# A change to a kernel

A Trainium2 kernel in raw Bass. Each change is traced through the code before it is run; then its result is given, and at the end why.

## The inputs

The reference program's inputs, by name, type and shape:

~~~text
x: float32 [32, 100, 128]
ctx_1024: float32 [32, 1444, 128]
mask_Bx1xSxS2_ik1: int32 [32, 1, 100, 1444]
mask_BxSxS2_ik1: int32 [32, 100, 1444]
mask_B_ik0: int32 [32]
g_xattn: float32 [4]
g_ffn: float32 [4]
L0_xattn_Wq: float32 [128, 128]
L0_xattn_bq: float32 [128]
L0_xattn_Wk: float32 [128, 128]
L0_xattn_bk: float32 [128]
L0_xattn_Wv: float32 [128, 128]
L0_xattn_bv: float32 [128]
L0_xattn_Wo: float32 [128, 128]
L0_xattn_bo: float32 [128]
L0_ffn_router_w: float32 [8, 128]
L0_ffn_rg: float32 [8, 128, 512]
L0_ffn_ru: float32 [8, 128, 512]
L0_ffn_rd: float32 [8, 512, 128]
L0_ffn_sg: float32 [128, 1024]
L0_ffn_su: float32 [128, 1024]
L0_ffn_sd: float32 [1024, 128]
L1_xattn_W_v: float32 [8, 8]
L1_xattn_W_o: float32 [128, 128]
L1_ffn_gw: float32 [128, 32]
L1_ffn_gb: float32 [32]
L1_ffn_w1: float32 [32, 128, 64]
L1_ffn_b1: float32 [32, 64]
L1_ffn_w3: float32 [32, 128, 64]
L1_ffn_b3: float32 [32, 64]
L1_ffn_w2: float32 [32, 64, 128]
L1_ffn_b2: float32 [32, 128]
L1_ffn_sw1: float32 [128, 128]
L1_ffn_sb1: float32 [128]
L1_ffn_sw3: float32 [128, 128]
L1_ffn_sb3: float32 [128]
L1_ffn_sw2: float32 [128, 128]
L1_ffn_sb2: float32 [128]
L2_xattn_Wq: float32 [128, 128]
L2_xattn_bq: float32 [128]
L2_xattn_Wk: float32 [128, 128]
L2_xattn_bk: float32 [128]
L2_xattn_Wv: float32 [128, 128]
L2_xattn_bv: float32 [128]
L2_xattn_ln_gamma: float32 [128]
L2_xattn_ln_beta: float32 [128]
L2_ffn_router_w: float32 [8, 128]
L2_ffn_gate_w: float32 [8, 352, 128]
L2_ffn_up_w: float32 [8, 352, 128]
L2_ffn_down_w: float32 [8, 128, 352]
L3_xattn_Wq: float32 [128, 128]
L3_xattn_Wk: float32 [128, 128]
L3_xattn_Wv: float32 [128, 128]
L3_xattn_Wo: float32 [128, 128]
L3_ffn_W_r: float32 [128, 128]
L3_ffn_W_k: float32 [128, 128]
L3_ffn_W_v: float32 [128, 128]
L3_ffn_mu_r: float32 [128]
L3_ffn_mu_k: float32 [128]
~~~

## The kernel

This version passes the check below. Parts that the changes do not touch are left out, as marked.

~~~python
import numpy as np
from contextlib import ExitStack
import concourse.bass as bass
from concourse import mybir
F32 = mybir.dt.float32
F32R = mybir.dt.float32r
BF16 = mybir.dt.bfloat16
I32 = mybir.dt.int32
ALU = mybir.AluOpType
ACT = mybir.ActivationFunctionType
AX = mybir.AxisListType
B = 32
S = 100
D = 128
# ... lines 15 to 17 left out
GROUPS = 4
HALF = HEADS // 2
KT = -(-KEYS // D)
LAST = KEYS - (KT - 1) * D
# ... lines 22 to 24 left out
BLK = 4
TOK = BLK * S
NBLK = B // BLK
FAR = -1.0e30
def bc(ap, axis, n):
    ap = ap.unsqueeze(axis)
    shape = list(ap.shape)
    shape[axis] = n
    return ap.broadcast_to(shape)
def needed(value):
    return not isinstance(value, int) or value > 0
# ... lines 36 to 39 left out
        self.nc, self.ctx, self.prefix, self.sems = nc, ctx, prefix, []
        ctx.callback(self.clear)
    def sb(self, name, shape, dt=F32):
        return self.ctx.enter_context(self.nc.sbuf_tensor(f"{self.prefix}_{name}", shape, dt))
    def ps(self, name, shape, dt=F32):
        return self.ctx.enter_context(self.nc.psum_tensor(f"{self.prefix}_{name}", shape, dt))
    def sem(self, name):
        self.sems.append(self.nc.alloc_semaphore(f"{self.prefix}_{name}"))
        return self.sems[-1]
# ... lines 49 to 51 left out
            def _(pool):
                self.nc.clear_and_free_semaphores(self.sems)
# ... lines 54 to 84 left out
        st = m.sb("stats", [S, B, 6])
        mean = m.sb("mean", [S, B])
        rstd = m.sb("rstd", [S, B])
        tmp = m.sb("tmp", [S, 4, B])
        xn = m.sb("xn", [S, 2, BLK, D])
        pt = [m.ps(f"pt{i}", [D, TOK]) for i in range(2)]
        dve_step = m.sem("dve_step")
        var_ready = m.sem("var_ready")
        root_ready = m.sem("root_ready")
        xn_ready = m.sem("xn_ready")
        turned = m.sem("turned")
        stored = m.sem("stored")
        block = ctx.enter_context(nc.Block())
# ... lines 98 to 100 left out
            def step(ins):
                steps[0] += 1
                ins.then_inc(dve_step, 1)
                dve.wait_ge(dve_step, steps[0])
# ... lines 105 to 118 left out
        def _(act):
            act.wait_ge(var_ready, 1)
            nc.scalar.activation(tmp[:, 3, :], tmp[:, 0, :], ACT.Sqrt).then_inc(root_ready, 1)
            with act.Fori(0, NBLK // 2) as n:
                for p in range(2):
                    act.wait_ge(turned, n * 2 * BLK + (p + 3) * BLK)
                    nc.scalar.activation(xnT[:, bass.ds((n * 2 + p) * TOK, TOK)], pt[p][:, :],
                                         ACT.Copy).then_inc(stored, 1)
# ... lines 127 to 139 left out
def attention_phase(nc, name, x, xnT, ident, w, dram, scale, gate, mask=None, lens=None):
    with ExitStack() as ctx:
        m = Memory(nc, ctx, name)
        sb, ps, sem = m.sb, m.ps, m.sem
# ... lines 144 to 171 left out
        NP = 4
# ... lines 173 to 206 left out
        weights_in = sem("weights_in")
# ... lines 208 to 222 left out
        dve_step = sem("dve_step")
# ... lines 224 to 229 left out
        block = ctx.enter_context(nc.Block())
# ... lines 231 to 510 left out
            def step(ins):
                steps["at"] += 1
                ins.then_inc(dve_step, 1)
                dve.wait_ge(dve_step, steps["at"])
# ... lines 515 to 673 left out
        def _(pe):
# ... lines 675 to 770 left out
            def concat_turn(b):
                to = ring("concat", b)
                pe.wait_ge(norm_ready, b + 1)
                pe.transpose(to[:, 0:S], concat[:, :], ident[0:S, 0:S]).then_inc(mx_full, 1)
# ... lines 775 to 824 left out
                    if u == V01_AT and b + 1 < B:
                        v_proj("v01", b + 1)
                    if u == V2_AT and b + 1 < B:
                        v_proj("v2", b + 1)
                    if u == K0_AT and b + 2 < B:
                        k_proj("k0", b + 2)
                    if u == K12_AT and b + 2 < B:
                        k_proj("k12", b + 2)
            pv_mm(B - 1, UNITS - 2)
            pv_mm(B - 1, UNITS - 1)
# ... lines 835 to 841 stand in the diff
Y_AT = LAG + 1
def ffn_phase(nc, name, x, ident, w, kind, gate, scratch):
    E = {"capacity": 8, "groups": 32, "first": 8}[kind]
    shared = {"capacity": 8, "groups": 1, "first": 0}[kind]
    routed = {"capacity": 32, "groups": 16, "first": 22}[kind]
    C = shared + routed
    NW = {"capacity": 8, "groups": 16, "first": 22}[kind]
    with ExitStack() as ctx:
        m = Memory(nc, ctx, name)
        sb, ps, sem = m.sb, m.ps, m.sem
        wg_lo, wg_hi = sb("wg_lo", [D, C, D], F32R), sb("wg_hi", [D, C, D], F32R)
        wu_lo, wu_hi = sb("wu_lo", [D, C, D], F32R), sb("wu_hi", [D, C, D], F32R)
        whole = sb("whole", [D, 2, 3, GROUP, D])
        wd_lo, wd_hi = sb("wd_lo", [D, C, D], F32R), sb("wd_hi", [D, C, D], F32R)
        router = sb("router", [D, E])
        before_ = sb("before", [S, S])
        lower = sb("lower", [S, 8, 8])
        rev = sb("rev", [S, E])
        PARTS = [(c, min(C, c + GROUP)) for c in range(0, C, GROUP)]
# ... lines 861 to 873 left out
        st = sb("stats", [S, B, 6])
        mean = sb("mean", [S, B])
        rstd = sb("rstd", [S, B])
        rms = sb("rms", [S, B])
        tmp = sb("tmp", [S, 4, B])
        xn = sb("xn", [S, BLK, D])
        xT = sb("xT", [D, TOK])
        xh, xl = sb("xh", [D, 2, TOK], F32R), sb("xl", [D, 2, TOK], F32R)
        prob = sb("prob", [S, BLK, E])
        expo = sb("expo", [S, BLK, E])
        masked = sb("masked", [S, BLK, E])
        hit = sb("hit", [S, BLK, E])
        key = sb("key", [S, BLK, E])
        chosen = sb("chosen", [S, BLK, E])
        weight = sb("weight", [S, BLK, E])
        col = sb("col", [S, 8, BLK])
        duel = sb("duel", [S, BLK, 8, 8])
        tie = sb("tie", [S, BLK, 8, 8])
        rank = sb("rank", [S, BLK, 8])
        pairs = sb("pairs", [S, BLK * 8, 6])
        group = sb("group", [S, BLK, 8])
        seen = sb("seen", [S, BLK + 1, 8])
        ones = sb("ones", [S, S])
        wT = sb("wT", [E, 2, TOK])
        wb = sb("wb", [D, 2, NW, TOK])
        NH = 4
        gs = sb("gs", [D, 2, TOK])
        hb = sb("hb", [D, NH + C % 2, TOK])
        hh, hl = sb("hh", [D, 2, TOK], F32R), sb("hl", [D, 2, TOK], F32R)
        yT = sb("yT", [D, TOK])
        p_g = [ps(f"g{i}", [D, 512]) for i in range(2)]
        p_u = [ps(f"u{i}", [D, 512]) for i in range(2)]
        p_y = ps("y", [D, 512])
        p_t = ps("t", [D, 512])
        p_r = ps("r", [D, 512])
        p_w = ps("w", [D, 512])
        passed = sem("passed_sp")
        weights_in = sem("weights_in")
        part_in = [sem(f"part_in{i}") for i in range(2)]
        rounded, w_split, xh_ready, xl_ready = sem("rounded"), sem("w_split"), sem("xh_ready"), sem("xl_ready")
        dve_step = sem("dve_step")
        var_ready, root_ready = sem("var_ready"), sem("root_ready")
        xn_ready, xn_turned, xT_ready = sem("xn_ready"), sem("xn_turned"), sem("xT_ready")
        logits_ready, shifted_ready, expo_ready = sem("logits_ready"), sem("shifted_ready"), sem("expo_ready")
        chosen_ready, place_ready, weight_ready = sem("chosen_ready"), sem("place_ready"), sem("weight_ready")
        w_turned, wT_ready, wT_out, wb_in = sem("w_turned"), sem("wT_ready"), sem("wT_out"), sem("wb_in")
        gu_ready, silu_ready, h_ready, hw_ready, down_done = (sem("gu_ready"), sem("silu_ready"), sem("h_ready"),
                                                             sem("hw_ready"), sem("down_done"))
        hh_ready, hl_ready = sem("hh_ready"), sem("hl_ready")
        yT_ready, y_turned, x_done = sem("yT_ready"), sem("y_turned"), sem("x_done")
        block = ctx.enter_context(nc.Block())
# ... lines 925 to 968 left out
            def part_load(p):
                c0, c1 = PARTS[p]
                if needed(3 * (p - 1)):
                    sp.wait_ge(w_split, 3 * (p - 1))
                for k, key_ in enumerate(("wg", "wu", "wd")):
                    sp.dma_start(whole[:, p % 2, k, 0:c1 - c0, :], w[key_][:, c0:c1, :]).then_inc(part_in[p % 2], 16)
# ... lines 975 to 1040 left out
            def round_weights(p):
                act.wait_ge(part_in[p % 2], 48 * (p // 2 + 1))
                c0, c1 = PARTS[p]
                act.activation(wg_hi[:, c0:c1, :], whole[:, p % 2, 0, 0:c1 - c0, :], ACT.Copy).then_inc(rounded, 1)
                act.activation(wu_hi[:, c0:c1, :], whole[:, p % 2, 1, 0:c1 - c0, :], ACT.Copy).then_inc(rounded, 1)
                act.activation(wd_hi[:, c0:c1, :], whole[:, p % 2, 2, 0:c1 - c0, :], ACT.Copy).then_inc(rounded, 1)
# ... lines 1047 to 1054 left out
            def result(n):
                act.wait_ge(down_done, C * num(n) + C)
                if needed(num(n)):
                    act.wait_ge(y_turned, num(n))
                act.activation(yT[:, :], p_y[:, 0:TOK], ACT.Identity, bias=bshared[:, 0:1] if biased else 0.0).then_inc(yT_ready, 1)
            def silu(n, c):
                act.wait_ge(gu_ready, C * num(n) + c + 1)
                if needed(C * num(n) + (c - 1 if c >= 2 else 0)):
                    act.wait_ge(h_ready, C * num(n) + (c - 1 if c >= 2 else 0))
                act.activation(gs[:, c % 2, :], p_g[c % 2][:, 0:TOK], ACT.Silu,
                               bias=bg[:, c:c + 1] if biased else 0.0).then_inc(silu_ready, 1)
# ... lines 1066 to 1090 left out
            def step(ins):
                steps["at"] += 1
                ins.then_inc(dve_step, 1)
                dve.wait_ge(dve_step, steps["loop"] + steps["at"])
# ... lines 1095 to 1207 left out
            def split_weights(p):
                c0, c1 = PARTS[p]
                for k, (low, upper) in enumerate(((wg_lo, wg_hi), (wu_lo, wu_hi), (wd_lo, wd_hi))):
                    dve.wait_ge(rounded, 3 * p + k + 1)
                    nc.vector.tensor_tensor(low[:, c0:c1, :], whole[:, p % 2, k, 0:c1 - c0, :],
                                            upper[:, c0:c1, :].bitcast(F32), ALU.subtract).then_inc(w_split, 1)
# ... lines 1214 to 1227 left out
            def hidden_low(n, c):
                dve.wait_ge(hh_ready, C * num(n) + c + 1)
                nc.vector.tensor_tensor(hl[:, half(n, c), :], hb[:, slot(n, c), :], hh[:, half(n, c), :].bitcast(F32),
                                        ALU.subtract).then_inc(hl_ready, 1)
# ... lines 1232 to 1267 left out
        def _(pe):
            pe.wait_ge(weights_in, LOADED)
            def prepare(n, part):
                if part == 0:
                    for j in range(BLK):
                        pe.wait_ge(xn_ready, BLK * num(n) + j + 1)
                        ins = pe.transpose(p_t[:, j * S:(j + 1) * S], xn[:, j, :], ident[0:S, 0:S])
                    ins.then_inc(xn_turned, 1)
                if part == 1:
                    pe.wait_ge(xT_ready, num(n) + 1)
# ... lines 1278 to 1282 left out
                    ins.then_inc(logits_ready, 1)
                if part == 2 and kind == "capacity":
                    pe.wait_ge(chosen_ready, num(n) + 1)
                    place = p_r[0:S, 256:256 + BLK * E]
                    pe.matmul(place, before_[:, :], chosen[:, :, :].rearrange("p b e -> p (b e)"), start=True, stop=False)
                    pe.matmul(place, ones[:, :], seen[:, 0:BLK, :].rearrange("p b e -> p (b e)"), start=False,
                              stop=True).then_inc(place_ready, 1)
# ... lines 1290 to 1298 left out
            def product(out_, hi, lo, upper, lower_, start=True, stop=True):
                pe.matmul(out_, lo, upper, start=start, stop=False)
                pe.matmul(out_, hi, lower_, start=False, stop=False)
                return pe.matmul(out_, hi, upper, start=False, stop=stop)
            def gate_up(n, c):
                if c == 0:
                    pe.wait_ge(xl_ready, num(n) + 1)
                if opening(n) and c % GROUP == 0:
                    pe.wait_ge(w_split, 3 * (c // GROUP) + 3)
                before = C * num(n) + (c - 1 if c >= 2 else 0)
                if needed(before):
                    pe.wait_ge(silu_ready, before)
                product(p_g[c % 2][:, 0:TOK], wg_hi[:, c, :], wg_lo[:, c, :], xh[:, par(n), :], xl[:, par(n), :])
                if needed(before):
                    pe.wait_ge(h_ready, before)
                product(p_u[c % 2][:, 0:TOK], wu_hi[:, c, :], wu_lo[:, c, :], xh[:, par(n), :], xl[:, par(n), :]).then_inc(gu_ready, 1)
            def down(n, c):
                if c == 0:
                    if needed(num(n)):
                        pe.wait_ge(yT_ready, num(n))
                if c == 1 and biased:
                    pe.matmul(p_y[:, 0:TOK], bd[:, :], wT[:, par(n), :], start=False, stop=False)
                pe.wait_ge(hl_ready, C * num(n) + c + 1)
                product(p_y[:, 0:TOK], wd_hi[:, c, :], wd_lo[:, c, :], hh[:, half(n, c), :], hl[:, half(n, c), :],
                        start=(c == 0), stop=(c == C - 1)).then_inc(down_done, 1)
            def y_turn(n, last):
                pe.wait_ge(yT_ready, num(n) + 1)
                pe.wait_ge(wT_ready, num(n) + (1 if last else 2))
                for j in range(BLK):
                    ins = pe.transpose(p_w[0:S, j * D:(j + 1) * D], yT[:, j * S:(j + 1) * S], ident[:, :])
                ins.then_inc(y_turned, 1)
            def iteration(n, more):
                for c in range(C):
# ... lines 1332 to 1334 left out
                        prepare(nxt(n, 1), AT["pe"].index(c))
                    gate_up(n, c)
                    if c >= LAG or not opening(n):
                        down(*earlier(n, c, LAG))
                if not more:
                    for c in range(C - LAG, C):
                        down(n, c)
                    y_turn(n, True)
            def prologue(n):
# ... lines 1344 to 1349 stand in the diff
        m = Memory(nc, ctx, name)
        sb, ps, sem = m.sb, m.ps, m.sem
        wq, wkT, wv = sb("wq", [D, D]), sb("wkT", [D, D]), sb("wv", [D, D])
        bq, bk, bv = sb("bq", [D, 1]), sb("bk", [D, 1]), sb("bv", [S, D])
        gamma, beta = sb("gamma", [S, D]), sb("beta", [S, D])
        loads = [(wq[:, :], w["wq"]), (wkT[:, :], w["wkT"]), (wv[:, :], w["wv"]), (bq[:, :], w["bq"]), (bk[:, :], w["bk"]),
                 (bv[:, :], w["bv"].partition_broadcast(S)), (gamma[:, :], w["gamma"].partition_broadcast(S)),
                 (beta[:, :], w["beta"].partition_broadcast(S))]
        LOADED = 16 * len(loads)
        ctxT = sb("ctxT", [D, 2, KEYS])
# ... lines 1360 to 1375 left out
        st = sb("stats", [S, B, 6])
        mean, rstd, tmp = sb("mean", [S, B]), sb("rstd", [S, B]), sb("tmp", [S, 4, B])
        p_s = [ps(f"scores{i}", [S, 512]) for i in range(NCH)]
        p_t = [ps(f"turned{i}", [D, 512]) for i in range(2)]
# ... lines 1380 to 1383 left out
        weights_in = sem("weights_in")
# ... lines 1385 to 1390 left out
        turned, turned_out, pv_done, oT_ready = sem("turned"), sem("turned_out"), sem("pv_done"), sem("oT_ready")
        wv_done, con_ready, dve_step = sem("wv_done"), sem("con_ready"), sem("dve_step")
        var_ready, root_ready = sem("var_ready"), sem("root_ready")
        normed, scaled, shifted = sem("normed"), sem("scaled"), sem("shifted")
        block = ctx.enter_context(nc.Block())
# ... lines 1396 to 1406 left out
        def _(sp):
            for dst, src in loads:
                sp.dma_start(dst, src).then_inc(weights_in, 16)
# ... lines 1410 to 1500 left out
            def step(ins):
                steps["at"] += 1
                ins.then_inc(dve_step, 1)
                dve.wait_ge(dve_step, steps["loop"] + steps["at"])
# ... lines 1505 to 1662 left out
def channel_mix_phase(nc, name, x, xnT, ident, w, gate):
    with ExitStack() as ctx:
        m = Memory(nc, ctx, name)
        sb, ps, sem = m.sb, m.ps, m.sem
# ... lines 1667 to 1677 left out
        p_y = [ps(f"y{i}", [S, 512]) for i in range(2)]
        weights_in = sem("weights_in")
        rest_ready, old_ready, mix_ready = sem("rest_ready"), sem("old_ready"), sem("mix_ready")
        rk_done, gate_ready, pos_ready, act_ready = sem("rk_done"), sem("gate_ready"), sem("pos_ready"), sem("act_ready")
        v_done, y_ready, turned, x_done, zeroed = sem("v_done"), sem("y_ready"), sem("turned"), sem("x_done"), sem("zeroed")
        block = ctx.enter_context(nc.Block())
# ... lines 1684 to 1692 left out
        def _(sp):
            for dst, src in loads:
                sp.dma_start(dst, src).then_inc(weights_in, 16)
        @block.gpsimd
        def _(pool):
            pool.memset(old[:, :, :, :, 0:1], 0.0).then_inc(zeroed, 1)
            pool.wait_ge(weights_in, 16 * len(loads))
            pool.tensor_scalar(rest[:, :], mu[:, :], -1.0, 1.0, ALU.mult, ALU.add).then_inc(rest_ready, 1)
# ... lines 1701 to 1738 left out
            def product(n):
                dve.wait_ge(gate_ready, num(n) + 1)
                dve.wait_ge(v_done, num(n) + 1)
                if needed(num(n) - 1):
                    dve.wait_ge(turned, num(n) - 1)
                nc.vector.tensor_tensor(y[:, par(n), :], p_v[par(n)][:, 0:TOK], gated[:, par(n), :], ALU.mult).then_inc(y_ready, 1)
# ... lines 1745 to 1764 left out
        def _(pe):
# ... lines 1766 to 1772 left out
            def value(n):
# ... lines 1774 to 1776 left out
                pe.matmul(p_v[par(n)][:, 0:TOK], wv[:, :], pos[:, par(n), :], start=True, stop=True).then_inc(v_done, 1)
            def turn(n):
                pe.wait_ge(y_ready, num(n) + 1)
                if needed(num(n) - 1):
                    pe.wait_ge(x_done, num(n) - 1)
                for j in range(BLK):
                    ins = pe.transpose(p_y[par(n)][:, j * D:(j + 1) * D], y[:, par(n), j * S:(j + 1) * S], ident[:, :])
                ins.then_inc(turned, 1)
            pe.wait_ge(weights_in, 16 * len(loads))
# ... lines 1786 to 1800 left out
def setup_phase(nc, A, x, ident, gates):
    with ExitStack() as ctx:
# ... lines 1803 to 1806 left out
        block = ctx.enter_context(nc.Block())
        @block.sync
        def _(sp):
            sp.dma_start(x[:, :, :], A["x"]).then_inc(loaded, 16)
            sp.dma_start(ident[:, :], A["ident"]).then_inc(loaded, 16)
            sp.dma_start(g[:, :], A["gates"].partition_broadcast(D)).then_inc(loaded, 16)
            sp.wait_ge(loaded, 48)
        @block.scalar
        def _(act):
            act.wait_ge(loaded, 48)
            nc.scalar.activation(gates[:, :], g[:, :], ACT.Tanh).then_inc(done, 1)
def store_phase(nc, x, out):
    with ExitStack() as ctx:
        stored = ctx.enter_context(nc.semaphore("x_stored"))
        block = ctx.enter_context(nc.Block())
        @block.sync
        def _(sp):
            sp.dma_start(out, x[:, :, :]).then_inc(stored, 16)
            sp.wait_ge(stored, 16)
def flamingo_kernel(nc, A, out):
    with ExitStack() as ctx:
        x = ctx.enter_context(nc.sbuf_tensor("x_res", [S, B, D], F32))
        ident = ctx.enter_context(nc.sbuf_tensor("ident", [D, D], F32))
        gates = ctx.enter_context(nc.sbuf_tensor("gates", [D, 8], F32))
        setup_phase(nc, A, x, ident, gates)
        dram = {"ctxT": A["ctxT"]}
        with nc.sbuf_tensor("xnT_a0", [D, B * S], F32) as xnT:
            layernorm_transposed(nc, "ln_a0", x, xnT, ident)
            w = {k: A["a0_" + k] for k in ("wq", "wk", "wv", "wo", "bq", "bk", "bv", "bo")} | {"blk": A["blk"]}
            attention_phase(nc, "a0", x, xnT, ident, w, dram, DK ** -0.5, gates[0:S, 0:1])
        scratch = [nc.dram_tensor(f"weights_by_token{i}", [32, TOK], F32, kind="Internal").ap() for i in range(2)]
        def ffn(name, kind, layer):
            keys = ("wg", "wu", "wd", "router") + (("bg", "bu", "bd", "bshared", "brouter") if kind == "groups" else ())
# ... lines 1840 to 1846 stand in the diff
            attention_phase(nc, "a1", x, xnT, ident, w, dram, D ** -0.5, gates[0:S, 1:2], mask=(A["mask1"], A["mask1T"]))
        ffn("f1", "groups", 1)
        with nc.sbuf_tensor("xnT_a2", [D, B * S], F32) as xnT:
            layernorm_transposed(nc, "ln_a2", x, xnT, ident)
            w = {k: A["a2_" + k] for k in ("wq", "wkT", "wv", "bq", "bk", "bv", "gamma", "beta")}
            wide_attention_phase(nc, "a2", x, xnT, ident, w, dram | {"mask2": A["mask2"], "ctxn": A["ctxn"]}, gates[0:S, 2:3])
        ffn("f2", "first", 2)
        with nc.sbuf_tensor("xnT_a3", [D, B * S], F32) as xnT:
            layernorm_transposed(nc, "ln_a3", x, xnT, ident)
            w = {k: A["a3_" + k] for k in ("wq", "wk", "wv", "wo")} | {k: A[k] for k in ("blk", "keyno", "iota")}
            attention_phase(nc, "a3", x, xnT, ident, w, dram, DK ** -0.5, gates[0:S, 3:4], lens=A["lens"])
        with nc.sbuf_tensor("xnT_f3", [D, B * S], F32) as xnT:
# ... lines 1859 to 1862 left out
def host_layout(np, inp):
# ... lines 1864 to 1869 left out
    rows = np.arange(D)
    L["blk"] = np.concatenate([(rows[:, None] % 32 // DK == np.arange(4)), (rows[:, None] % 16 == np.arange(HEADS))],
                              axis=1).astype(np.float32)
# ... lines 1873 to 1894 left out
    def first(w):
        return w.reshape(D, -1, D)
# ... lines 1897 to 1937 left out
~~~

## The check

Each version is built for the chip and then run in the instruction-level simulator with its race detector on. The run must end, and the outputs must be finite and agree with the reference within bounds. A version can fail by a data race, a semaphore race, a deadlock, NaN or inf, wrong values, a read of memory that it has not written, or a refusal by the build. The simulator fills memory that was never written with NaN and refuses most reads of bytes that still belong to an earlier tile.

## Change 1, to the kernel above

~~~diff
--- before.py
+++ after.py
@@ -835,7 +835,6 @@
             out_turn(B - 1)
             concat_turn(B - 1)
             out_proj(B - 1)
-CAPACITY = int(1.25 * B * S / 8)
 GROUP = 2
 SPLIT_LAG = 2
 LAG = 3
@@ -1344,6 +1343,530 @@
                 for part in range(4):
                     prepare(n, part)
             all_blocks(pe, prologue, iteration)
+CAPACITY = int(1.25 * B * S / 8)
+SLOT = CAPACITY // 4
+ROW = 132
+FULL = 1 << 20
+QUARTERS = 4
+QB = B // QUARTERS
+def dispatched_ffn_phase(nc, name, x, ident, w, gate, rows_by_slot, rows_by_token):
+    E = 8
+    SHARED, OWN = 8, 4
+    PART = 2
+    AHEAD = 3
+    SPLIT_LAG, DOWN_LAG, Y_LAG, TURN_LAG = 2, 3, 4, 5
+    dense = SHARED * NBLK
+    TILES = dense + OWN * E
+    RINGS = SHARED + OWN * AHEAD
+    LOADS = 2
+    U32 = mybir.dt.uint32
+    with ExitStack() as ctx:
+        m = Memory(nc, ctx, name)
+        sb, ps, sem = m.sb, m.ps, m.sem
+        wg_lo, wg_hi = sb("wg_lo", [D, RINGS, D], F32R), sb("wg_hi", [D, RINGS, D], F32R)
+        wu_lo, wu_hi = sb("wu_lo", [D, RINGS, D], F32R), sb("wu_hi", [D, RINGS, D], F32R)
+        wd_lo, wd_hi = sb("wd_lo", [D, RINGS, D], F32R), sb("wd_hi", [D, RINGS, D], F32R)
+        whole = sb("whole", [D, 2, 3, PART, D])
+        router = sb("router", [D, E])
+        before_ = sb("before", [S, S])
+        lower = sb("lower", [S, 8, 8])
+        st = sb("stats", [S, B, 6])
+        mean = sb("mean", [S, B])
+        rstd = sb("rstd", [S, B])
+        rms = sb("rms", [S, B])
+        tmp = sb("tmp", [S, 4, B])
+        rows = sb("rows", [S, B * 2 * ROW])
+        sent = rows[:, :].rearrange("p (b k r) -> p b k r", b=B, k=2)
+        back = rows[:, 0:2 * B * D].rearrange("p (k r) -> p k r", k=2)
+        xT = sb("xT", [D, 2, TOK])
+        xh, xl = sb("xh", [D, NBLK, TOK], F32R), sb("xl", [D, NBLK, TOK], F32R)
+        prob = sb("prob", [S, QB, E])
+        expo = sb("expo", [S, QB, E])
+        col = sb("col", [S, 3, QB])
+        duel = sb("duel", [S, QB, E, E])
+        tie = sb("tie", [S, QB, E, E])
+        rank = sb("rank", [S, QB, E])
+        pick = sb("pick", [S, 2, QB, E])
+        picked = sb("picked", [S, 2, QB, E])
+        chosen = sb("chosen", [S, QB, E])
+        carry = sb("carry", [S, E])
+        count = sb("count", [S, E])
+        limit = sb("limit", [S, E])
+        late = sb("late", [S, QB, E])
+        place = sb("place", [S, QB, E])
+        slot_f = sb("slot_f", [S, 2, QB])
+        slots = sb("slots", [S, QUARTERS, 2, QB], U32)
+        pair = sb("pair", [S, 2, QB])
+        ones = sb("ones", [S, S])
+        blank = sb("blank", [SLOT, ROW])
+        zero = sb("zero", [S, D])
+        got = sb("got", [SLOT, 3, 4, ROW])
+        gh, gl = sb("gh", [D, 2, CAPACITY], F32R), sb("gl", [D, 2, CAPACITY], F32R)
+        NH = 4
+        gs = sb("gs", [D, 2, CAPACITY])
+        hb = sb("hb", [D, NH, CAPACITY])
+        hh, hl = sb("hh", [D, 2, CAPACITY], F32R), sb("hl", [D, 2, CAPACITY], F32R)
+        yT = sb("yT", [D, CAPACITY])
+        yg = sb("yg", [SLOT, 2, 4, D])
+        p_g = [ps(f"g{i}", [D, 512]) for i in range(2)]
+        p_u = [ps(f"u{i}", [D, 512]) for i in range(2)]
+        p_y = ps("y", [D, 512])
+        p_t = ps("t", [D, 512])
+        p_r = ps("r", [S, 512])
+        p_w = ps("w", [D, 512])
+        weights_in = sem("weights_in")
+        part_in = [sem(f"part_in{i}") for i in range(2)]
+        blank_made, inited = sem("blank_made"), sem("inited")
+        consts_made = sem("consts_made")
+        rounded, w_split = sem("rounded"), sem("w_split")
+        dve_step = sem("dve_step")
+        var_ready, root_ready = sem("var_ready"), sem("root_ready")
+        xn_ready, copied, turned = sem("xn_ready"), sem("copied"), sem("turned")
+        xT_ready, xh_ready, xl_ready = sem("xT_ready"), sem("xh_ready"), sem("xl_ready")
+        logits_ready, shifted_ready, expo_ready = sem("logits_ready"), sem("shifted_ready"), sem("expo_ready")
+        chosen_ready, place_ready, slots_ready = sem("chosen_ready"), sem("place_ready"), sem("slots_ready")
+        sent_in = sem("sent_in")
+        got_in = [sem(f"got_in{i}") for i in range(3)]
+        gu_ready, silu_ready, h_ready, down_done = sem("gu_ready"), sem("silu_ready"), sem("h_ready"), sem("down_done")
+        hh_ready, hl_ready = sem("hh_ready"), sem("hl_ready")
+        yT_ready, y_turned, y_done = sem("yT_ready"), sem("y_turned"), sem("y_done")
+        put = [sem(f"put{i}") for i in range(3)]
+        back_in = [sem(f"back_in{i}") for i in range(QUARTERS)]
+        block = ctx.enter_context(nc.Block())
+        groups = NBLK + E
+        def group(g):
+            return g // SHARED if g < dense else NBLK + (g - dense) // OWN
+        def width(mth):
+            return TOK if mth < NBLK else CAPACITY
+        def final(mth):
+            return SHARED * (mth + 1) - 1 if mth < NBLK else dense + OWN * (mth - NBLK + 1) - 1
+        def first(g):
+            return g % SHARED == 0 if g < dense else (g - dense) % OWN == 0
+        def weights_of(g):
+            if g < dense:
+                return g % SHARED
+            return SHARED + (g - dense) % (OWN * AHEAD)
+        def ended(g):
+            if 0 <= g < TILES and final(group(g)) == g:
+                return group(g)
+            return None
+        shared_parts = SHARED // PART
+        PARTS = (SHARED + OWN * E) // PART
+        def part_home(p):
+            if p < shared_parts:
+                return PART * p
+            return SHARED + PART * ((p - shared_parts) % (OWN * AHEAD // PART))
+        def part_of(g):
+            if g < SHARED:
+                return g // PART if g % PART == 0 else None
+            if g >= dense and (g - dense) % PART == 0:
+                return shared_parts + (g - dense) // PART
+            return None
+        per = OWN // PART
+        part_at = {}
+        for p in range(1, shared_parts):
+            part_at[PART * (p - 1)] = p
+        for p in range(shared_parts, PARTS):
+            e, half = divmod(p - shared_parts, per)
+            if e < AHEAD:
+                part_at[dense // 2 + 4 * (p - shared_parts)] = p
+            else:
+                part_at[dense + OWN * (e - 2) + 2 + 2 * half] = p
+        def x_splits(mth):
+            if mth < NBLK:
+                return xh[:, mth, :], xl[:, mth, :]
+            return gh[:, mth % 2, :], gl[:, mth % 2, :]
+        turn_at = {dense: NBLK}
+        for e in range(1, E):
+            turn_at[dense + OWN * (e - 1) + 1] = NBLK + e
+        split_at = {dense: NBLK}
+        low_at = {dense: NBLK}
+        for e in range(1, E):
+            split_at[dense + OWN * (e - 1) + 2] = NBLK + e
+            low_at[dense + OWN * (e - 1) + 3] = NBLK + e
+        xn_at, logits_at = {}, {}
+        for n in range(2, NBLK):
+            at = SHARED * (n // 2 - 1) + 4 * (n % 2)
+            xn_at[at] = n
+            turn_at[at + 1] = n
+            split_at[at + 2] = n
+            logits_at[at + 3] = n
+            low_at[at + 3] = n
+        rank_at, expo_at, choose_at, place_at, slots_at = {}, {}, {}, {}, {}
+        for q in range(QUARTERS):
+            rank_at[SHARED * q + 1] = q
+            expo_at[SHARED * q + 2] = q
+            choose_at[SHARED * q + 3] = q
+            place_at[SHARED * q + 6] = q
+            slots_at[SHARED * (q + 1)] = q
+        @block.sync
+        def _(sp):
+            def part_load(p):
+                if needed(3 * (p - 1)):
+                    sp.wait_ge(w_split, 3 * (p - 1))
+                for k, key in enumerate(("wg", "wu", "wd")):
+                    sp.dma_start(whole[:, p % 2, k, :, :], w[key][:, PART * p:PART * (p + 1), :]).then_inc(part_in[p % 2], 16)
+            sp.dma_start(router[:, :], w["router"]).then_inc(weights_in, 16)
+            part_load(0)
+            part_load(1)
+            sp.dma_start(before_[:, :], w["before"]).then_inc(weights_in, 16)
+            sp.dma_start(lower[:, :, :], w["lower"].partition_broadcast(S)).then_inc(weights_in, 16)
+            sp.wait_ge(blank_made, 1)
+            sp.dma_start(rows_by_slot.rearrange("(a p) r -> p a r", p=SLOT), bc(blank[:, :], 1, 4 * E)).then_inc(inited, 16)
+            sp.wait_ge(blank_made, 2)
+            for k in range(2):
+                sp.dma_start(rows_by_token[k].rearrange("(s b) d -> s b d", b=B), bc(zero[:, :], 1, B)).then_inc(inited, 16)
+            for p in range(2, shared_parts + per * AHEAD):
+                part_load(p)
+            def slots_load(e):
+                if e >= 3:
+                    sp.wait_ge(put[e % 3], 64 * (e // 3))
+                sp.dma_start(got[:, e % 3, :, :],
+                             rows_by_slot[e * CAPACITY:(e + 1) * CAPACITY].rearrange("(j p) r -> p j r", p=SLOT)
+                             ).then_inc(got_in[e % 3], 16)
+            sp.wait_ge(sent_in, 16 * 2 * B)
+            for e in range(3):
+                slots_load(e)
+            for e in range(AHEAD, E):
+                for half in range(per):
+                    part_load(shared_parts + per * e + half)
+                slots_load(e)
+            for i in range(3):
+                sp.wait_ge(put[i], 64 * len(range(i, E, 3)))
+            for q in range(QUARTERS):
+                for k in range(2):
+                    sp.dma_start(back[:, k, q * QB * D:(q + 1) * QB * D],
+                                 rows_by_token[k].rearrange("(s b) d -> s (b d)", b=B)[:, q * QB * D:(q + 1) * QB * D]
+                                 ).then_inc(back_in[q], 16)
+            for q in range(QUARTERS):
+                sp.wait_ge(back_in[q], 32)
+        @block.gpsimd
+        def _(pool):
+            pool.memset(blank[:, 0:D + 1], 0.0).then_inc(consts_made, 1)
+            pool.memset(blank[:, D + 1:ROW].bitcast(U32), FULL).then_inc(consts_made, 1)
+            pool.wait_ge(consts_made, 2)
+            pool.sem_inc(blank_made, 1)
+            pool.memset(zero[:, :], 0.0).then_inc(blank_made, 1)
+            pool.iota(limit[:, :], [[CAPACITY, E]], base=CAPACITY, channel_multiplier=0,
+                      allow_small_or_imprecise_dtypes=True).then_inc(consts_made, 1)
+            pool.iota(carry[:, :], [[CAPACITY // S, E]], base=0, channel_multiplier=0,
+                      allow_small_or_imprecise_dtypes=True).then_inc(consts_made, 1)
+            pool.memset(ones[:, :], 1.0).then_inc(consts_made, 1)
+            for k in range(2):
+                pool.iota(sent[:, :, k, D + 1:ROW].bitcast(U32), [[1, B], [0, ROW - D - 1]], base=B * S * k,
+                          channel_multiplier=B).then_inc(consts_made, 1)
+            pool.wait_ge(consts_made, 7)
+            pool.wait_ge(inited, 48)
+            for q in range(QUARTERS):
+                pool.wait_ge(copied, 2 * q + 2)
+                pool.wait_ge(slots_ready, q + 1)
+                for k in range(2):
+                    for j in range(QB):
+                        pool.indirect_dma_start(rows_by_slot, bass.IndirectOffsetOnAxis(ap=slots[:, q, k, j:j + 1], axis=0),
+                                                sent[:, q * QB + j, k, :], None, bounds_check=E * CAPACITY - 1,
+                                                oob_is_err=False).then_inc(sent_in, 16)
+            for e in range(E):
+                pool.wait_ge(y_done, NBLK + e + 1)
+                for j in range(4):
+                    pool.indirect_dma_start(rows_by_token.rearrange("k t d -> (k t) d"),
+                                            bass.IndirectOffsetOnAxis(ap=got[:, e % 3, j, D + 1:D + 2].bitcast(U32), axis=0),
+                                            yg[:, e % 2, j, :], None, bounds_check=2 * B * S - 1,
+                                            oob_is_err=False).then_inc(put[e % 3], 16)
+        @block.scalar
+        def _(act):
+            act.wait_ge(var_ready, 1)
+            act.activation(tmp[:, 3, :], tmp[:, 0, :], ACT.Sqrt).then_inc(root_ready, 1)
+            act.wait_ge(var_ready, 2)
+            act.activation(tmp[:, 3, :], tmp[:, 0, :], ACT.Sqrt).then_inc(root_ready, 1)
+            def split_x(mth):
+                act.wait_ge(turned, mth + 1)
+                if mth < NBLK:
+                    if mth >= 2:
+                        act.wait_ge(logits_ready, mth - 1)
+                        act.wait_ge(xl_ready, mth - 1)
+                    act.activation(xT[:, mth % 2, :], p_t[:, 0:TOK], ACT.Copy).then_inc(xT_ready, 1)
+                elif mth >= NBLK + 2:
+                    act.wait_ge(gu_ready, final(mth - 2) + 1)
+                act.activation(x_splits(mth)[0], p_t[:, 0:width(mth)], ACT.Copy).then_inc(xh_ready, 1)
+            def copy_rows(n):
+                act.wait_ge(xn_ready, BLK * (n + 1))
+                act.activation(sent[:, BLK * n:BLK * (n + 1), 1, 0:D], sent[:, BLK * n:BLK * (n + 1), 0, 0:D],
+                               ACT.Copy).then_inc(copied, 1)
+            def exponent(q):
+                act.wait_ge(shifted_ready, q + 1)
+                act.activation(expo[:, :, :], prob[:, :, :], ACT.Exp).then_inc(expo_ready, 1)
+            def round_weights(p):
+                act.wait_ge(part_in[p % 2], 48 * (p // 2 + 1))
+                e = (p - shared_parts) // per
+                if e >= AHEAD:
+                    act.wait_ge(down_done, dense + OWN * (e - AHEAD) + PART * ((p - shared_parts) % per + 1))
+                at = part_home(p)
+                act.activation(wg_hi[:, at:at + PART, :], whole[:, p % 2, 0, :, :], ACT.Copy).then_inc(rounded, 1)
+                act.activation(wu_hi[:, at:at + PART, :], whole[:, p % 2, 1, :, :], ACT.Copy).then_inc(rounded, 1)
+                act.activation(wd_hi[:, at:at + PART, :], whole[:, p % 2, 2, :, :], ACT.Copy).then_inc(rounded, 1)
+            def round_hidden(g):
+                n = width(group(g))
+                act.wait_ge(h_ready, g + 1)
+                if needed(g - 1):
+                    act.wait_ge(down_done, g - 1)
+                act.activation(hh[:, g % 2, 0:n], hb[:, g % NH, 0:n], ACT.Copy).then_inc(hh_ready, 1)
+            def result(mth):
+                act.wait_ge(down_done, final(mth) + 1)
+                if needed(mth):
+                    act.wait_ge(y_turned, mth)
+                act.activation(yT[:, 0:width(mth)], p_y[:, 0:width(mth)], ACT.Copy).then_inc(yT_ready, 1)
+            def silu(g):
+                n = width(group(g))
+                act.wait_ge(gu_ready, g + 1)
+                if needed(g - 1):
+                    act.wait_ge(h_ready, g - 1)
+                act.activation(gs[:, g % 2, 0:n], p_g[g % 2][:, 0:n], ACT.Silu).then_inc(silu_ready, 1)
+            split_x(0)
+            round_weights(0)
+            split_x(1)
+            copy_rows(0)
+            copy_rows(1)
+            for g in range(TILES):
+                if g in split_at:
+                    split_x(split_at[g])
+                    if split_at[g] < NBLK:
+                        copy_rows(split_at[g])
+                if g in expo_at:
+                    exponent(expo_at[g])
+                if g in part_at:
+                    round_weights(part_at[g])
+                if g >= SPLIT_LAG:
+                    round_hidden(g - SPLIT_LAG)
+                if ended(g - Y_LAG) is not None:
+                    result(ended(g - Y_LAG))
+                silu(g)
+            for g in range(TILES - SPLIT_LAG, TILES):
+                round_hidden(g)
+            result(groups - 1)
+        @block.vector
+        def _(dve):
+            steps = {"at": 0}
+            def mark(ins):
+                steps["at"] += 1
+                ins.then_inc(dve_step, 1)
+            def step(ins):
+                mark(ins)
+                dve.wait_ge(dve_step, steps["at"])
+            for b in range(B):
+                mark(nc.vector.bn_stats(st[:, b, :], x[:, b, :]))
+            dve.wait_ge(dve_step, B)
+            rstd_steps(nc, dve, step, st, mean[:, :], rstd[:, :], tmp, var_ready, root_ready, 1e-5)
+            eps = 1.1920929e-07
+            t, v = tmp[:, 1, :], tmp[:, 0, :]
+            step(nc.vector.tensor_scalar(t, v, -1e-5, None, ALU.add))
+            step(nc.vector.tensor_tensor(t, t, rstd[:, :], ALU.mult))
+            step(nc.vector.tensor_tensor(t, t, rstd[:, :], ALU.mult))
+            nc.vector.tensor_scalar(v, t, eps, None, ALU.add).then_inc(var_ready, 1)
+            def normalise(n):
+                for j in range(BLK):
+                    b = n * BLK + j
+                    nc.vector.tensor_scalar(sent[:, b, 0, 0:D], x[:, b, :], mean[:, b:b + 1], rstd[:, b:b + 1],
+                                            ALU.subtract, ALU.mult).then_inc(xn_ready, 1)
+            normalise(0)
+            normalise(1)
+            dve.wait_ge(root_ready, 2)
+            step(nc.vector.reciprocal(rms[:, :], tmp[:, 3, :]))
+            step(nc.vector.tensor_tensor(t, rms[:, :], rms[:, :], ALU.mult))
+            step(nc.vector.tensor_tensor(t, t, v, ALU.mult))
+            step(nc.vector.tensor_scalar(t, t, -0.5, 1.5, ALU.mult, ALU.add))
+            step(nc.vector.tensor_tensor(rms[:, :], rms[:, :], t, ALU.mult))
+            def low_x(mth):
+                dve.wait_ge(xh_ready, mth + 1)
+                hi, lo = x_splits(mth)
+                src = xT[:, mth % 2, :] if mth < NBLK else p_t[:, 0:CAPACITY]
+                nc.vector.tensor_tensor(lo, src, hi.bitcast(F32), ALU.subtract).then_inc(xl_ready, 1)
+            def softmax_start(q):
+                dve.wait_ge(logits_ready, 2 * q + 2)
+                logits = p_r[:, q * QB * E:(q + 1) * QB * E].rearrange("p (b e) -> p b e", b=QB)
+                step(nc.vector.tensor_tensor(prob[:, :, :], logits, bc(rms[:, q * QB:(q + 1) * QB], 2, E), ALU.mult))
+                step(nc.vector.tensor_reduce(col[:, 0, :], prob[:, :, :], AX.X, ALU.max))
+                nc.vector.tensor_tensor(prob[:, :, :], prob[:, :, :], bc(col[:, 0, :], 2, E),
+                                        ALU.subtract).then_inc(shifted_ready, 1)
+            def choose(q):
+                dve.wait_ge(expo_ready, q + 1)
+                step(nc.vector.tensor_reduce(col[:, 1, :], expo[:, :, :], AX.X, ALU.add))
+                step(nc.vector.reciprocal(col[:, 2, :], col[:, 1, :]))
+                step(nc.vector.tensor_tensor(prob[:, :, :], expo[:, :, :], bc(col[:, 2, :], 2, E), ALU.mult))
+                mine, others = bc(prob[:, :, :], 3, E), bc(prob[:, :, :], 2, E)
+                mark(nc.vector.tensor_tensor(duel[:, :, :, :], others, mine, ALU.is_gt))
+                step(nc.vector.tensor_tensor(tie[:, :, :, :], others, mine, ALU.is_equal))
+                step(nc.vector.tensor_tensor(tie[:, :, :, :], tie[:, :, :, :], bc(lower[:, :, :], 1, QB), ALU.mult))
+                step(nc.vector.tensor_tensor(duel[:, :, :, :], duel[:, :, :, :], tie[:, :, :, :], ALU.add))
+                step(nc.vector.tensor_reduce(rank[:, :, :], duel[:, :, :, :], AX.X, ALU.add))
+                if q > 0:
+                    dve.wait_ge(place_ready, q)
+                nc.vector.tensor_scalar(chosen[:, :, :], rank[:, :, :], 2.0, None, ALU.is_lt).then_inc(chosen_ready, 1)
+                for k in range(2):
+                    mark(nc.vector.tensor_scalar(pick[:, k, :, :], rank[:, :, :], float(k), None, ALU.is_equal))
+                dve.wait_ge(dve_step, steps["at"])
+            def slots_of(q):
+                dve.wait_ge(place_ready, q + 1)
+                at = p_r[:, 256 + q * QB * E:256 + (q + 1) * QB * E].rearrange("p (b e) -> p b e", b=QB)
+                mark(nc.vector.tensor_reduce(count[:, :], chosen[:, :, :].rearrange("p b e -> p e b"), AX.X, ALU.add))
+                step(nc.vector.tensor_tensor(late[:, :, :], at, bc(limit[:, :], 1, QB), ALU.is_ge))
+                mark(nc.vector.tensor_tensor(carry[:, :], carry[:, :], count[:, :], ALU.add))
+                step(nc.vector.scalar_tensor_tensor(place[:, :, :], late[:, :, :], float(FULL), at, ALU.mult, ALU.add))
+                step(nc.vector.tensor_tensor(picked[:, :, :, :], pick[:, :, :, :], bc(place[:, :, :], 1, 2), ALU.mult))
+                step(nc.vector.tensor_reduce(slot_f[:, :, :], picked[:, :, :, :], AX.X, ALU.add))
+                mark(nc.vector.tensor_copy(slots[:, q, :, :], slot_f[:, :, :]))
+                step(nc.vector.tensor_tensor(picked[:, :, :, :], pick[:, :, :, :], bc(prob[:, :, :], 1, 2), ALU.mult))
+                step(nc.vector.tensor_reduce(pair[:, :, :], picked[:, :, :, :], AX.X, ALU.add))
+                step(nc.vector.tensor_tensor(col[:, 1, :], pair[:, 0, :], pair[:, 1, :], ALU.add))
+                step(nc.vector.reciprocal(col[:, 2, :], col[:, 1, :]))
+                nc.vector.tensor_tensor(sent[:, q * QB:(q + 1) * QB, :, D].rearrange("p b k -> p k b"), pair[:, :, :],
+                                        bc(col[:, 2, :], 1, 2), ALU.mult).then_inc(slots_ready, 1)
+            def split_weights(p):
+                at = part_home(p)
+                for k, (low, upper) in enumerate(((wg_lo, wg_hi), (wu_lo, wu_hi), (wd_lo, wd_hi))):
+                    dve.wait_ge(rounded, 3 * p + k + 1)
+                    nc.vector.tensor_tensor(low[:, at:at + PART, :], whole[:, p % 2, k, :, :],
+                                            upper[:, at:at + PART, :].bitcast(F32), ALU.subtract).then_inc(w_split, 1)
+            def hidden(g):
+                n = width(group(g))
+                dve.wait_ge(silu_ready, g + 1)
+                if needed(g - NH + 1):
+                    dve.wait_ge(hl_ready, g - NH + 1)
+                nc.vector.tensor_tensor(hb[:, g % NH, 0:n], p_u[g % 2][:, 0:n], gs[:, g % 2, 0:n], ALU.mult).then_inc(h_ready, 1)
+            def hidden_low(g):
+                n = width(group(g))
+                dve.wait_ge(hh_ready, g + 1)
+                nc.vector.tensor_tensor(hl[:, g % 2, 0:n], hb[:, g % NH, 0:n], hh[:, g % 2, 0:n].bitcast(F32),
+                                        ALU.subtract).then_inc(hl_ready, 1)
+            def finish(mth):
+                dve.wait_ge(y_turned, mth + 1)
+                if mth < NBLK:
+                    at = x[:, BLK * mth:BLK * (mth + 1), :].rearrange("p b d -> p (b d)")
+                    nc.vector.scalar_tensor_tensor(at, p_w[0:S, :], gate, at, ALU.mult, ALU.add).then_inc(y_done, 1)
+                    return
+                e = mth - NBLK
+                if e >= 2:
+                    dve.wait_ge(put[(e - 2) % 3], 64 * ((e - 2) // 3 + 1))
+                nc.vector.tensor_tensor(yg[:, e % 2, :, :], p_w[0:SLOT, :].rearrange("p (j d) -> p j d", j=4),
+                                        got[:, e % 3, :, D:D + 1].broadcast_to([SLOT, 4, D]), ALU.mult).then_inc(y_done, 1)
+            low_x(0)
+            split_weights(0)
+            low_x(1)
+            dve.wait_ge(weights_in, 48)
+            dve.wait_ge(consts_made, 7)
+            for g in range(TILES):
+                if g in xn_at:
+                    normalise(xn_at[g])
+                if g in low_at:
+                    low_x(low_at[g])
+                if g in slots_at:
+                    slots_of(slots_at[g])
+                if g in rank_at:
+                    softmax_start(rank_at[g])
+                if g in choose_at:
+                    choose(choose_at[g])
+                if g in part_at:
+                    split_weights(part_at[g])
+                if g >= SPLIT_LAG:
+                    hidden_low(g - SPLIT_LAG)
+                hidden(g)
+                if ended(g - TURN_LAG) is not None:
+                    finish(ended(g - TURN_LAG))
+            for g in range(TILES - SPLIT_LAG, TILES):
+                hidden_low(g)
+            finish(groups - 1)
+            for q in range(QUARTERS):
+                dve.wait_ge(back_in[q], 32)
+                at = x[:, q * QB:(q + 1) * QB, :].rearrange("p b d -> p (b d)")
+                for k in range(2):
+                    step(nc.vector.scalar_tensor_tensor(at, back[:, k, q * QB * D:(q + 1) * QB * D], gate, at, ALU.mult, ALU.add))
+        @block.tensor
+        def _(pe):
+            def turn(mth):
+                if needed(mth):
+                    pe.wait_ge(xh_ready, mth)
+                if mth > NBLK:
+                    pe.wait_ge(xl_ready, mth)
+                if mth < NBLK:
+                    for j in range(BLK):
+                        pe.wait_ge(xn_ready, BLK * mth + j + 1)
+                        ins = pe.transpose(p_t[:, j * S:(j + 1) * S], sent[:, BLK * mth + j, 0, 0:D], ident[0:S, 0:S])
+                else:
+                    e = mth - NBLK
+                    pe.wait_ge(got_in[e % 3], 16 * (e // 3 + 1))
+                    for j in range(4):
+                        ins = pe.transpose(p_t[:, j * SLOT:(j + 1) * SLOT], got[:, e % 3, j, 0:D], ident[0:SLOT, 0:SLOT])
+                ins.then_inc(turned, 1)
+            def logits(n):
+                pe.wait_ge(xT_ready, n + 1)
+                for j in range(BLK):
+                    ins = pe.matmul(p_r[:, (n * BLK + j) * E:(n * BLK + j + 1) * E], xT[:, n % 2, j * S:(j + 1) * S], router[:, :],
+                                    start=True, stop=True)
+                ins.then_inc(logits_ready, 1)
+            def place_of(q):
+                pe.wait_ge(chosen_ready, q + 1)
+                base = 256 + q * QB * E
+                pe.matmul(p_r[:, base:base + QB * E], before_[:, :], chosen[:, :, :].rearrange("p b e -> p (b e)"),
+                          start=True, stop=False)
+                for j in range(1, QB):
+                    pe.matmul(p_r[:, base + j * E:base + QB * E], ones[:, :],
+                              chosen[:, 0:QB - j, :].rearrange("p b e -> p (b e)"), start=False, stop=False)
+                pe.matmul(p_r[:, base:base + QB * E].rearrange("p (b e) -> p b e", b=QB), ones[:, :],
+                          bc(carry[:, :], 1, QB), start=False, stop=True).then_inc(place_ready, 1)
+            def product(out_, hi, lo, upper, lower_, start=True, stop=True):
+                pe.matmul(out_, lo, upper, start=start, stop=False)
+                pe.matmul(out_, hi, lower_, start=False, stop=False)
+                return pe.matmul(out_, hi, upper, start=False, stop=stop)
+            def gate_up(g):
+                mth, at = group(g), weights_of(g)
+                n = width(mth)
+                up, low = x_splits(mth)
+                if first(g):
+                    pe.wait_ge(xl_ready, mth + 1)
+                if part_of(g) is not None:
+                    pe.wait_ge(w_split, 3 * part_of(g) + 3)
+                if needed(g - 1):
+                    pe.wait_ge(silu_ready, g - 1)
+                product(p_g[g % 2][:, 0:n], wg_hi[:, at, :], wg_lo[:, at, :], up, low)
+                if needed(g - 1):
+                    pe.wait_ge(h_ready, g - 1)
+                product(p_u[g % 2][:, 0:n], wu_hi[:, at, :], wu_lo[:, at, :], up, low).then_inc(gu_ready, 1)
+            def down(g):
+                mth, at = group(g), weights_of(g)
+                n = width(mth)
+                if first(g) and needed(mth):
+                    pe.wait_ge(yT_ready, mth)
+                pe.wait_ge(hl_ready, g + 1)
+                product(p_y[:, 0:n], wd_hi[:, at, :], wd_lo[:, at, :], hh[:, g % 2, 0:n], hl[:, g % 2, 0:n],
+                        start=first(g), stop=(final(mth) == g)).then_inc(down_done, 1)
+            def y_turn(mth):
+                pe.wait_ge(yT_ready, mth + 1)
+                if needed(mth):
+                    pe.wait_ge(y_done, mth)
+                n = S if mth < NBLK else SLOT
+                for j in range(4):
+                    ins = pe.transpose(p_w[0:n, j * D:(j + 1) * D], yT[:, j * n:(j + 1) * n], ident[:, :])
+                ins.then_inc(y_turned, 1)
+            turn(0)
+            turn(1)
+            pe.wait_ge(weights_in, 48)
+            logits(0)
+            logits(1)
+            pe.wait_ge(consts_made, 7)
+            for g in range(TILES):
+                if ended(g - TURN_LAG) is not None:
+                    y_turn(ended(g - TURN_LAG))
+                if g in turn_at:
+                    turn(turn_at[g])
+                if g in logits_at:
+                    logits(logits_at[g])
+                if g in place_at:
+                    place_of(place_at[g])
+                gate_up(g)
+                if g >= DOWN_LAG:
+                    down(g - DOWN_LAG)
+            for g in range(TILES - DOWN_LAG, TILES):
+                down(g)
+            y_turn(groups - 1)
 def wide_attention_phase(nc, name, x, xnT, ident, w, dram, gate):
     SCALE = D ** -0.5
     with ExitStack() as ctx:
@@ -1840,7 +2363,10 @@
             w = {k: A[f"{name}_{k}"] for k in keys} | {k: A[k] for k in ("before", "lower", "rev" + ("32" if kind == "groups" else "8"))}
             w["rev"] = w["rev32" if kind == "groups" else "rev8"]
             ffn_phase(nc, name, x, ident, w, kind, gates[0:S, 4 + layer:5 + layer], scratch)
-        ffn("f0", "capacity", 0)
+        rows_by_slot = nc.dram_tensor("rows_by_slot", [8 * CAPACITY, ROW], F32, kind="Internal").ap()
+        rows_by_token = nc.dram_tensor("rows_by_token", [2, B * S, D], F32, kind="Internal").ap()
+        w = {k: A[f"f0_{k}"] for k in ("wg", "wu", "wd", "router")} | {k: A[k] for k in ("before", "lower")}
+        dispatched_ffn_phase(nc, "f0", x, ident, w, gates[0:S, 4:5], rows_by_slot, rows_by_token)
         with nc.sbuf_tensor("xnT_a1", [D, B * S], F32) as xnT:
             layernorm_transposed(nc, "ln_a1", x, xnT, ident)
             w = {k: A["a1_" + k] for k in ("wq", "wk", "wv", "wo")} | {"blk": A["blk"]}
~~~

### Trace

1. The diff, hunk by hunk.
   - `CAPACITY` moves below `ffn_phase`.
   - New constants: `SLOT = CAPACITY // 4`, `ROW`, `FULL`, `QUARTERS`, `QB`.
   - New `dispatched_ffn_phase`: SBUF weight rings, `rows`, `got`, `yg`, `xh/xl`, `gh/gl`; eight PSUM tensors; semaphores including `got_in`, `put`, `back_in`, `turned`, `yT_ready`, `y_turned`, `y_done`; programs on all five engines, those of ACT, DVE and PE scheduled by tile number `g`.
   - `flamingo_kernel`: `ffn("f0", "capacity", 0)` gives way to two DRAM tensors and a call of the new phase.

2. Constants. NBLK = 8 and CAPACITY = int(1.25·3200/8) = 500, so SLOT = 125. dense = 64, TILES = 64 + 32 = 96, RINGS = 20, groups = 16. The moving operands of `product` are 400 or 500 columns, within 512. PSUM is g, g, u, u, y, t, r, w: eight banks, exactly full.

3. Does SBUF fit? Bytes per partition:
   - residual, identity, gates: 16928
   - six rings: 61440
   - `whole`: 6144
   - `rows`: 33792
   - `xT`: 3200
   - `xh/xl`: 25600
   - `got`: 6336
   - `gh/gl`: 8000
   - `gs`: 4000
   - `hb`: 8000
   - `hh/hl`: 8000
   - `yT`: 2000
   - `yg`: 4096

   Router and statistics buffers add about 11 KB. The sum is near 199 KB, against about 213 KB usable by the Trainium skill. Closed.

4. Constants from the pool. `consts_made` gets two blank memsets, two iotas, one `ones` memset and two id iotas: 7, as waited. `inited` gets 16 + 32 = 48, as waited. `carry` starts at 5·e on 100 partitions, so the `ones` product gives 500·e, the expert's base; `limit` is 500 + 500·e. A late row gets FULL added, exceeds `bounds_check` 3999 and is skipped. Blank rows carry id FULL, beyond 6399. Closed.

5. DMA counts. `part_in` gets 48 per part; `part_load(p)` waits for `w_split` 3(p-1), so part p-2 has been consumed first. `sent_in` is waited only at its total, 1024. `put[e % 3]` gets 64 per expert; `finish(e+2)` and `slots_load(e+3)` wait for that value before the next user of that semaphore. `back` aliases `sent`, but SP has waited for every send and every put first. Closed. The 64 scatters into `rows_by_slot` are not ordered with each other, but each valid slot number is unique; how a detector treats the indirect range is not shown.

6. Bank r: PE writes logits and places, DVE reads them. Is `logits(4)` at g=11 behind `softmax_start(1)` at DVE g=9? PE's `down(7)` at g=10 waits for `hl_ready` 8, made by `hidden_low(7)` later in DVE g=9: ordered. For q=0, `logits(2)` is at g=3 and `softmax_start(0)` at DVE g=1. No `down` has run yet. `gate_up(2)` waits only for `h_ready` 1, which is `hidden(0)` at DVE g=0, and `xT_ready` 3 comes from `split_x(2)`, ahead of `exponent(0)` on ACT. So no printed wait orders this pair. The columns differ (64–95 written, 0–63 read), but the bank and quadrants are shared, which the Trainium skill calls a collision if simultaneous. After `hidden(0)`, PE still has three 400-column matmuls while DVE reads 64 elements, so actual overlap is unlikely. Possible, not certain.

7. Ring refill for expert 3. ACT's `round_weights(10)` at g=70 waits for `down_done` 66, made by `down(65)` at PE g=68; part 11 at g=72 waits for 68, made at PE g=70. `gate_up(76)` waits for `w_split` 33, part 10. SP's `slots_load(3)` waits for `put[0]` 64 after `finish(8)` at DVE g=72, and PE's `turn(11)` is at g=73. DVE g=72 needs only PE g=72 and ACT g=72. No cycle there.

8. Result pipeline at the first trips. `final(0)` = 7. ACT runs `result(0)` at g=11 (`ended(g - Y_LAG)`, lag 4). PE runs `y_turn(0)` and DVE `finish(0)` at g=12 (`ended(g - TURN_LAG)`, lag 5). PE's `down(8)` at g=11 waits for `yT_ready` 1, made by ACT at g=11 before `silu(11)`. Runs.

9. Middle trip, expert 0: mth 8, `final(8)` = 67, so `result(8)` at g=71 and `y_turn(8)` and `finish(8)` at g=72. Experts are now only four tiles long while the turn lag is five. Does every group still get its turn before the loop ends?

10. Last trips. `final(mth)` = `dense + OWN * (mth - NBLK + 1) - 1`.
    - mth 13: 64 + 24 - 1 = 87. `result(13)` at g=91, `y_turn(13)` at g=92. In range.
    - mth 14: 64 + 28 - 1 = 91. `result(14)` at g=95, the last trip. `y_turn(14)` and `finish(14)` would need g=96, but `for g in range(TILES)` stops at 95.
    - mth 15: 95. `result(15)` is handled by the tail.

11. Do the tails pick up group 14? PE's tail is `down(93)` to `down(95)`, then only `y_turn(groups - 1)`, which is `y_turn(15)`. DVE's tail is the two `hidden_low` calls, then only `finish(groups - 1)`. ACT's tail is two `round_hidden` calls and `result(groups - 1)`. So `y_turn(14)` and `finish(14)` are never issued.

12. Semaphore values there. `y_turned` is incremented once per `y_turn`: groups 0 to 13 give 14. ACT's `result(15)` executes `act.wait_ge(y_turned, mth)` with 15, while `yT_ready` stands at 15 after groups 0 to 14. PE's `y_turn(15)` waits for `yT_ready` 16, which only `result(15)` can make. ACT waits for PE and PE waits for ACT. DVE's `finish(15)` waits for `y_turned` 16. The pool, having seen `y_done` reach 14, waits for 15, and SP waits for the outstanding `put` totals. Nothing else increments any of these.

13. Does anything before this stop the tail? PE's `down(92)` at g=95, the first of group 15, waits for `yT_ready` 15, which `result(14)` at ACT g=95 supplies; its own wait of `y_turned` 14 is met by `y_turn(13)`. So the program gets as far as the tail and stops there.

14. Weighing. The missing turn of group 14 blocks ACT, PE, DVE, Pool and SP on every schedule, independent of data. The unordered pair on bank r is met earlier but is only possible, on disjoint columns and with time to spare. The indirect scatters are a smaller doubt. The forecast is a hang at the end of the dispatched phase.

Verdict before the run: it deadlocks (chance of passing: 3 in 100).

### Result

The version failed with a data race.

~~~text
PsumBankConflict: PSUM bank conflict (core 0): PE WRITE(f0_r) and the earlier DVE READ(f0_r) both use PSUM bank 6, partitions 0-31, and nothing orders them: the earlier instruction is DVE instruction #2171 and engine PE is only synchronized with DVE instructions through #2170.
Prior Instruction I-21433 : DVE TensorTensor wait:S[f0_logits_ready]>=2 out=[dt.float32@f0_prob_set:[[64, 100], [1, 64]]] in=[dt.float32@f0_r_set:[[512, 100], [1, 64]], dt.float32@f0_rms_set:[[32, 100], [1, 8], [0, 8]]] op=AluOpType.mult  update:S[f0_dve_step]++1
Current Instruction I-22372 :  PE Matmult wait:S[f0_xT_ready]>=3 out=[dt.float32@f0_r_set+64:[[512, 100], [1, 8]]] in=[dt.float32@f0_router_set:[[8, 128], [1, 8]], dt.float32@f0_xT_set:[[800, 128], [1, 100]]] start_tensor_calc=True stop_tensor_calc=True tile_size=(128, 128) tile_position=(0, 0) 
~~~

## Trying a fix

Step 6 found this pair: the PE write waiting for `xT_ready` 3 is `logits(2)`; DVE #2171 is the first read in `softmax_start(0)`, and PE has seen DVE only through #2170. `logits` must wait for `shifted_ready`. Steps 10 to 12 name the lost group 14, also mended.

~~~diff
--- before.py
+++ after.py
@@ -1774,5 +1774,6 @@
             for g in range(TILES - SPLIT_LAG, TILES):
                 hidden_low(g)
-            finish(groups - 1)
+            for mth in range(groups - 2, groups):
+                finish(mth)
             for q in range(QUARTERS):
                 dve.wait_ge(back_in[q], 32)
@@ -1799,4 +1800,6 @@
             def logits(n):
                 pe.wait_ge(xT_ready, n + 1)
+                if n >= 2:
+                    pe.wait_ge(shifted_ready, n // 2)
                 for j in range(BLK):
                     ins = pe.matmul(p_r[:, (n * BLK + j) * E:(n * BLK + j + 1) * E], xT[:, n % 2, j * S:(j + 1) * S], router[:, :],
@@ -1867,5 +1870,6 @@
             for g in range(TILES - DOWN_LAG, TILES):
                 down(g)
-            y_turn(groups - 1)
+            for mth in range(groups - 2, groups):
+                y_turn(mth)
 def wide_attention_phase(nc, name, x, xnT, ident, w, dram, gate):
     SCALE = D ** -0.5
~~~

`shifted_ready` 1 follows the bank's read at DVE g=1, which needs only `logits(0)` and `logits(1)`, so PE's new wait at g=3 closes no cycle. The tails now issue `y_turn(14)` before `y_turn(15)`, and `finish(14)` likewise, so `y_turned` 15 frees `result(15)`. No memory or semaphore is added. The indirect scatters and the numerical result have not yet been shown to pass; they are the main remaining risk. Chance of passing: 77 in 100.

The patched version passed the check.

The pass confirms that `shifted_ready` orders the reported pair; the patched version was not run on a chip. The wait cures the fault but also holds `logits(2)` past the two later operations of `softmax_start(0)`. The tail loops were not tested alone.

"`logits` must wait for `shifted_ready`" is too strong: `h_ready` 2 also follows the read. "needs only `logits(0)` and `logits(1)`" is false: `hidden(0)` comes first on DVE. It needs `gate_up(0)`, which PE issues at g=0, so the new wait still closes no cycle.

## Why change 1 failed

The deciding rule, in the message and on the Trainium skill's PSUM page, is bank by quadrant, so disjoint columns do not help. The phase is new: before the change this layer ran through `ffn_phase`, without this schedule.

On a chip a simultaneous access raises `PSUM_COLLISION` and can corrupt the read. Three 400-column matmuls lie between `h_ready` 1 and the write, so actual overlap is uncertain and was not run.

The trace in hindsight. Step 6 found the exact pair and wrote "no printed wait orders this pair", correctly. Its "`gate_up(2)` waits only for `h_ready` 1" is false: the call also waits for `w_split` 6 and `silu_ready` 1. Neither follows the read, so the finding holds. It then softened this with "actual overlap is unlikely. Possible, not certain", and step 14 ranked it below the hang for "disjoint columns and with time to spare". The unchecked assumption was that the check needs real overlap. Its text says a race detector is on, and such a detector asks for an ordering chain. This pair is at g=3, while the hang comes only after g=95, so the race is met first.

Steps 10 to 12 stand in the code: `y_turn(14)` and `finish(14)` are not issued there, so `result(15)` waits for `y_turned` 15 in vain. No run reached that hang. The patched version issues both calls in its tails and ran to the end.

To carry over. When a new schedule lets two engines access one PSUM bank in the same quadrant, look for a chain of semaphores that orders the two accesses, whichever comes first. If none exists, treat the pair as a conflict, whatever the column ranges or the slack in time.
